# A change to a kernel

A Trainium2 kernel in raw Bass. Each change is traced through the code before it is run; then its result is given, and at the end why.

## The inputs

The reference program's inputs, by name, type and shape:

~~~text
x: float32 [8, 512, 256]
ctx_1024: float32 [8, 512, 256]
mask_Bx1xSxS2_ik1: int32 [8, 1, 512, 512]
mask_Bx1x1xS2_ff0: float32 [8, 1, 1, 512]
L0_xattn_Wv: float32 [256, 256]
L0_xattn_bv: float32 [256]
L0_xattn_Wk: float32 [256, 256]
L0_xattn_bk: float32 [256]
L0_xattn_Wq: float32 [256, 256]
L0_xattn_bq: float32 [256]
L0_xattn_Wo: float32 [256, 256]
L0_xattn_bo: float32 [256]
L0_ffn_W_router: float32 [256, 4]
L0_ffn_W1: float32 [4, 256, 1024]
L0_ffn_b1: float32 [4, 1024]
L0_ffn_Wo: float32 [1024, 256]
L0_ffn_bo: float32 [256]
L0_ffn_ln_gamma: float32 [256]
L0_ffn_ln_beta: float32 [256]
L1_xattn_ln_g: float32 [256]
L1_xattn_ln_b: float32 [256]
L1_xattn_w_in: float32 [1024, 256]
L1_xattn_wp_w1: float32 [128, 256]
L1_xattn_wp_b1: float32 [128]
L1_xattn_wp_ln_g: float32 [128]
L1_xattn_wp_ln_b: float32 [128]
L1_xattn_wp_w2: float32 [3, 128]
L1_xattn_wp_b2: float32 [3]
L1_xattn_w_out: float32 [256, 1024]
L1_xattn_b_out: float32 [256]
L1_ffn_gate_w: float32 [16, 256]
L1_ffn_up_w: float32 [16, 1024, 256]
L1_ffn_up_b: float32 [16, 1024]
L1_ffn_gw: float32 [16, 1024, 256]
L1_ffn_gb: float32 [16, 1024]
L1_ffn_down_w: float32 [16, 256, 1024]
L1_ffn_down_b: float32 [16, 256]
L1_ffn_sh_gate_w: float32 [512, 256]
L1_ffn_sh_up_w: float32 [512, 256]
L1_ffn_sh_down_w: float32 [256, 512]
L2_xattn_Wq: float32 [256, 256]
L2_xattn_bq: float32 [256]
L2_xattn_Wk: float32 [256, 256]
L2_xattn_bk: float32 [256]
L2_xattn_Wv: float32 [256, 256]
L2_xattn_bv: float32 [256]
L2_xattn_Wo: float32 [256, 256]
L2_xattn_bo: float32 [256]
L2_ffn_w1: float32 [256, 1024]
L2_ffn_b1: float32 [1024]
L2_ffn_w2: float32 [1024, 256]
L2_ffn_b2: float32 [256]
L3_xattn_Wq: float32 [256, 256]
L3_xattn_bq: float32 [256]
L3_xattn_Wkv: float32 [256, 512]
L3_xattn_bkv: float32 [512]
L3_xattn_Wp: float32 [256, 256]
L3_xattn_bp: float32 [256]
L3_ffn_Wg: float32 [256, 8]
L3_ffn_We: float32 [8, 256, 256]
L3_ffn_be: float32 [8, 256]
~~~

## The kernel

This version passes the check below. Parts that the changes do not touch are left out, as marked.

~~~python
from contextlib import ExitStack, contextmanager
import concourse.bass as bass
from concourse import mybir
from concourse.alu_op_type import AluOpType as ALU
ACT = mybir.ActivationFunctionType
F32 = mybir.dt.float32
BF16 = mybir.dt.bfloat16
F32R = mybir.dt.float32r
I32 = mybir.dt.int32
U32 = mybir.dt.uint32
AX_X = mybir.AxisListType.X
P = 128
B = 8
S = 512
D = 256
N_TOK = B * S
TB = S // P
NT = N_TOK // P
KD = D // P
# ... lines 20 to 23 left out
def batch_loop(nc, count, sems, build_body):
    with nc.Fori(0, count) as b:
        with nc.Block() as block:
            build_body(block, b)
        for s in sems:
            nc.sync.sem_clear(s)
        nc.all_engine_barrier()
# ... lines 31 to 34 left out
        def sem(name):
            taken.append(held.enter_context(nc.semaphore(prefix + name)))
            return taken[-1]
# ... lines 38 to 41 left out
def chained(eng, sem, base=0):
    count = [0]
# ... lines 44 to 47 left out
    link.count = lambda: count[0]
# ... lines 49 to 52 left out
        def _(sp):
            for tile, src in loads:
                sp.dma_start(tile, src).then_inc(done, 16)
            sp.wait_ge(done, 16 * len(loads))
# ... lines 57 to 60 left out
    sem = ctx.enter_context(stage_semaphores(nc, prefix))
# ... lines 62 to 71 left out
    f.sems = [f.var_ready, f.std_ready, f.xn_ready, f.xT_in_psum, f.xT_ready]
# ... lines 73 to 75 left out
        last = nc.vector.bn_stats(f.stats[:, t, :], tile_of(t))
    link(last)
    for t in range(TB):
        last = nc.vector.bn_aggr(f.meanvar[:, t, :], f.stats[:, t, :])
    link(last)
    nc.vector.tensor_scalar(f.var[:], f.meanvar[:, :, 1], eps, None, ALU.add).then_inc(f.var_ready, 1)
def ln_apply(nc, dve, link, f, tile_of, done=1):
# ... lines 83 to 99 left out
        sem = ctx.enter_context(stage_semaphores(nc, prefix + "ls_"))
# ... lines 101 to 108 left out
            def _(sp):
                for n, (src, _, _) in enumerate(items):
                    if n >= 2:
                        sp.wait_ge(low_done, n - 1)
                    sp.dma_start(part(n), src).then_inc(loaded[n % 2], 16)
            @block.scalar
            def _(act):
                for n, (_, high, _) in enumerate(items):
                    act.wait_ge(loaded[n % 2], 16 * (n // 2 + 1))
                    nc.scalar.copy(high, part(n)).then_inc(high_done, 1)
            @block.vector
            def _(dve):
                for n, (_, high, low) in enumerate(items):
                    dve.wait_ge(high_done, n + 1)
                    nc.vector.tensor_tensor(low, part(n), high.bitcast(F32), ALU.subtract).then_inc(low_done, 1)
                dve.wait_ge(low_done, len(items))
# ... lines 125 to 128 left out
        last = nc.tensor.matmul(out, wl, xh, start=False, stop=stop and n == len(pairs) - 1, **kw)
# ... lines 130 to 136 left out
    def __init__(self, nc, ctx, G, prefix, psT, buffers=2):
        sb = lambda n, s, d=F32: ctx.enter_context(nc.sbuf_tensor(prefix + n, s, d))
        sem = ctx.enter_context(stage_semaphores(nc, prefix + "f_"))
        self.nc, self.G, self.psT = nc, G, psT
# ... lines 141 to 150 left out
    def vector_norm(self, dve, n, b, first=False):
# ... lines 152 to 180 left out
    def tensor_turn(self, pe, n, first=False):
# ... lines 182 to 188 left out
    def parts(self, s, k, cols=slice(0, S)):
# ... lines 190 to 197 left out
        sem = ctx.enter_context(stage_semaphores(nc, "m3_"))
# ... lines 199 to 207 left out
        mx, z, rz = sb("mx", [P, TB]), sb("z", [P, TB]), sb("rz", [P, TB])
# ... lines 209 to 213 left out
        loaded, lower_set, set_up = sem("loaded"), sem("lower_set"), sem("set_up")
        logits_ready, shifted, exp_ready, y_ready, y_used, chain = (
            sem(n) for n in ("logits_ready", "shifted", "exp_ready", "y_ready", "y_used", "chain"))
# ... lines 217 to 295 left out
    sem = ctx.enter_context(stage_semaphores(nc, prefix + "bp_"))
    whole, high, rest = sb("bp_whole", [2, n]), sb("bp_high", [2, n], F32R), sb("bp_rest", [2, n])
    loaded, step = sem("loaded"), sem("step")
    with nc.Block() as block:
        @block.sync
        def _(sp):
            sp.dma_start(whole[:], vector.rearrange("(a n) -> a n", a=1).partition_broadcast(2)).then_inc(loaded, 16)
# ... lines 303 to 315 left out
        def _(pool):
            nc.gpsimd.memset(lower[:], 1.0).then_inc(lower_set, 1)
            pool.wait_ge(lower_set, 1)
            nc.gpsimd.affine_select(out=lower[:], in_=lower[:], compare_op=ALU.is_gt, fill=0.0, base=0,
                                    pattern=[[1, E], [-1, E]], channel_multiplier=0).then_inc(lower_set, 1)
            pool.wait_ge(lower_set, 2)
# ... lines 322 to 326 left out
        last = nc.vector.tensor_tensor(eq[:, t], rows, cols, ALU.is_equal)
    link(last)
    for t in range(TB):
        last = nc.vector.tensor_tensor(eq[:, t], eq[:, t], lower[:], ALU.mult)
# ... lines 331 to 333 left out
def moe_top1(nc, A, G):
    E, F = 4, 1024
    MF = F // P
    LOW_ROW = 32
    ROWS = LOW_ROW + E
    with ExitStack() as ctx:
        sb = lambda n, s, d=F32: ctx.enter_context(nc.sbuf_tensor("m0_" + n, s, d))
        psum = lambda n, s, d=F32: ctx.enter_context(nc.psum_tensor("m0_" + n, s, d))
        sem = ctx.enter_context(stage_semaphores(nc, "m0_"))
# ... lines 343 to 366 left out
        loaded, consts_set, set_up = sem("loaded"), sem("consts_set"), sem("set_up")
# ... lines 368 to 370 left out
        h_free, parts_free, y_taken, y_stats_done, y_stats_seen, y_var_ready, y_std_ready, chain, tail_chain = (
            sem(n) for n in ("h_free", "parts_free", "y_taken", "y_stats_done", "y_stats_seen", "y_var_ready", "y_std_ready",
                             "chain", "tail_chain"))
# ... lines 374 to 401 left out
            def _(pool):
                ones = y[0:E, 0].rearrange("p t d -> p (t d)")[:, 0:E * P].rearrange("p (e q) -> p e q", e=E)
                nc.gpsimd.memset(ones, 0.0).then_inc(consts_set, 1)
                pool.wait_ge(consts_set, 3)
                nc.gpsimd.affine_select(out=ones, in_=ones, compare_op=ALU.not_equal, fill=1.0, base=0,
                                        pattern=[[-1, E], [0, P]], channel_multiplier=1).then_inc(consts_set, 1)
# ... lines 408 to 588 left out
def pwl_ffn(nc, A, G):
    F = 1024
# ... lines 591 to 595 left out
    with ExitStack() as ctx:
        sb = lambda n, s, d=F32: ctx.enter_context(nc.sbuf_tensor("p2_" + n, s, d))
        psum = lambda n, s, d=F32: ctx.enter_context(nc.psum_tensor("p2_" + n, s, d))
        sem = ctx.enter_context(stage_semaphores(nc, "p2_"))
# ... lines 600 to 605 left out
        b1, b2, ones2 = sb("b1", [2, F], F32R), sb("b2", [2, D], F32R), sb("ones2", [2, S], F32R)
# ... lines 607 to 624 left out
            def _(dve):
                for tile, value in ((rounder, ROUNDER), (unrounder, -ROUNDER / Q), (knot0, -ROUNDER * KNOT),
                                    (knot1, KNOT - ROUNDER * KNOT)):
                    nc.vector.memset(tile[:], value).then_inc(consts_set, 1)
                dve.wait_ge(consts_set, 4)
        with nc.Block() as block:
            @block.tensor
            def _(pe):
                def hidden(number, m, s):
# ... lines 634 to 661 left out
            def _(act):
                act.sem_inc(psH_free, AHEAD)
                act.sem_inc(y_free, 1)
                def steps(number, m):
# ... lines 666 to 702 left out
            def _(pool):
                def fall(number, m):
                    pool.wait_ge(g_ready, number + 1)
                    pool.wait_ge(t_ready, number + 1)
                    nc.gpsimd.tensor_tensor(drop[:, m % 2, :], g0[:, m % 2, :], g1[:, m % 2, :], ALU.subtract).then_inc(drop_ready, 1)
                fall(0, 0)
                batches(pool, lambda b, u: [fall(b * MF + m + 1, (m + 1) % MF) for m in range(MF)])
# ... lines 710 to 753 left out
H = 16
DH = D // H
VW = DH + 1
VP = 32
# ... lines 758 to 772 stand in the diff
        sem = ctx.enter_context(stage_semaphores(nc, nm))
        psT, psK, psQ = psum("psT", [P, KD, S]), psum("psK", [P, KD, S]), psum("psQ", [P, KD, S])
        psV = psum("psV", [P, TB, D])
        f = Front(nc, ctx, G, nm, psT)
# ... lines 777 to 780 left out
        V = sb("V", [P, 2, TB, H, VP])
        kf, qf, rest_k, rest_q = (sb(n, [P, KD, S]) for n in ("kf", "qf", "rest_k", "rest_q"))
        kp, qp = sb("kp", [P, 2, 3, KD, S], BF16), sb("qp", [P, 2, 3, KD, S], BF16)
        loaded, set_up = sem("loaded"), sem("set_up")
        cT_loaded, v_stored, k_stored, q_stored = ([sem(n + "0"), sem(n + "1")] for n in ("cT_loaded", "v_stored", "k_stored", "q_stored"))
# ... lines 786 to 794 left out
            def _(sp):
                for tile, src in ((bq[:], w.bq), (bk[:], w.bk), (bv[:], bcast_row(w.bv))):
                    sp.dma_start(tile, src).then_inc(loaded, 16)
                sp.wait_ge(loaded, 48)
# ... lines 799 to 808 left out
        def rounds(eng, step):
# ... lines 810 to 812 left out
        with nc.Block() as block:
            @block.sync
            def _(sp):
                sp.dma_start(cT[:, 0], ctxT[:, :, 0:S]).then_inc(cT_loaded[0], 16)
                def store_parts(third, parts, dram, stored, b, u):
# ... lines 818 to 824 stand in the diff
                    sp.dma_start(cT[:, 1 - u], ctxT[:, :, bass.ds(((b + 1) % B) * S, S)]).then_inc(cT_loaded[1 - u], 16)
                    sp.wait_ge(v_taken, b + 2)
                    sp.sem_inc(seen, 1)
                    sp.dma_start(v_dram[bass.ds(b, 1)].rearrange("a t p c -> p (a t) c"), V[:, u].rearrange("p t h v -> p t (h v)")
                                 ).then_inc(v_stored[u], 16)
                    store_parts(k_third, kp, k_dram, k_stored, b, u)
                    store_parts(q_third, qp, q_dram, q_stored, b, u)
# ... lines 832 to 839 stand in the diff
                f.tensor_turn(pe, 0, first=True)
                def project(out, n, moving):
                    wh, wl = parts_of[n]
# ... lines 843 to 846 left out
                def step(b, u, i):
# ... lines 848 to 859 left out
                    project(psQ, "wq", lambda k: f.parts(u, k)).then_inc(q_in_psum, 1)
                    f.tensor_turn(pe, b + 1)
                rounds(pe, step)
            @block.scalar
            def _(act):
# ... lines 865 to 878 stand in the diff
                    last.then_inc(first, 1)
                f.scalar_roots(act, 0)
                context_high(0, 1)
# ... lines 882 to 894 left out
            def _(dve):
# ... lines 896 to 921 left out
                rounds(dve, step)
def attention(nc, A, G, nm, w, q_scale, hidden=None, added=None):
    mask_row = STACK
# ... lines 925 to 934 stand in the diff
        sb = lambda n, s, d=F32: ctx.enter_context(nc.sbuf_tensor(nm + n, s, d))
        psum = lambda n, s, d=F32: ctx.enter_context(nc.psum_tensor(nm + n, s, d))
        sem = ctx.enter_context(stage_semaphores(nc, nm))
        wo, bo = sb("wo", [P, KD, D]), sb("bo", [P, D])
        qs, ks = sb("qs", [P, PAIR, H, S], BF16), sb("ks", [P, PAIR, H, S], BF16)
        V = sb("V", [P, PAIR, TB, H, VP])
        mx = sb("mx", [P, PAIR, NG, GH, TB])
        nmx, nrest = sb("nmx", [P, TB, GH]), sb("nrest", [P, TB, GH])
        nparts = sb("nparts", [P, TB, 3, GH], BF16)
        npartsT = sb("npartsT", [3 * GH, S], BF16)
        pT = sb("pT", [P, 2, TB, S])
        oh = sb("oh", [P, GH, P])
        rden, oraw, on = sb("rden", [P, GH, TB]), sb("oraw", [P, GH, TB, VW]), sb("on", [P, TB, D])
        oT = sb("oT", [P, KD, S])
        psA = psum("psA", [P, 2, 2, S])
        psS = psum("psS", [P, 2, S])
        psO = psum("psO", [P, GH, P])
        psX = psum("psX", [P, S])
        loaded, set_up = sem("loaded"), sem("set_up")
        group_loaded = [[sem(f"group_loaded{p}{g}") for g in range(NG)] for p in range(PAIR)]
        max_stored = [[sem(f"max_stored{p}{g}") for g in range(NG)] for p in range(PAIR)]
        v_loaded = [sem("v_loaded0"), sem("v_loaded1")]
        a_ready, a_used, max_ready, s_ready, exp_done, head_done, pv_done, o_copied, oh_ready, on_ready = (
            sem(n) for n in ("a_ready", "a_used", "max_ready", "s_ready", "exp_done", "head_done", "pv_done", "o_copied",
# ... lines 959 to 977 stand in the diff
                         v_dram[bass.ds(b, 1)].rearrange("a t p c -> p (a t) c")).then_inc(v_loaded[par], 16)
        if added is not None:
            madd, mparts, mrest = sb("madd", [B, S]), sb("mparts", [B, 3, S], BF16), sb("mrest", [B, S])
            with nc.Block() as block:
                @block.sync
                def _(sp):
                    sp.dma_start(madd[:], added.rearrange("b x y s -> b (x y s)")).then_inc(loaded, 16)
                    sp.wait_ge(set_up, 1)
                    for i in range(3):
                        sp.dma_start(added_dram[i].rearrange("(b s) -> b s", b=B), mparts[:, i, :]).then_inc(loaded, 16)
                    sp.wait_ge(loaded, 16 * 6)
                @block.vector
                def _(dve):
                    link = chained(dve, chain)
                    dve.wait_ge(loaded, 16 * 3)
                    split_parts(nc, link, madd[:], [mparts[:, i, :] for i in range(3)], mrest[:]).then_inc(set_up, 1)
# ... lines 994 to 996 left out
        if hidden is not None:
            mask, maskT, score = hidden
            m_int = sb("m_int", [P, TB, S], I32)
            hide_q, hide_k = sb("hide_q", [P, PAIR, TB, S], BF16), sb("hide_k", [P, PAIR, TB, S], BF16)
# ... lines 1001 to 1004 left out
            score_bias = sb("score_bias", [P, 1])
            mask4 = mask.rearrange("b x (t p) s -> b p (x t) s", p=P)
            maskT4 = maskT.rearrange("b (t p) s -> b p t s", p=P)
        def load_mask(sp, which, b):
            sp.dma_start(m_int[:], which[bass.ds(b, 1)].rearrange("a p t s -> p (a t) s")).then_inc(mask_loaded, 16)
        def mask_by_query(link, par):
            link(nc.gpsimd.tensor_scalar(hide_q[:, par], m_int[:], 0.0, HIDDEN, ALU.is_equal, ALU.mult))
            return least_maximum(link, par)
        def least_maximum(link, par):
            src, n = hide_q[:, par], S // 2
            while n:
                link(nc.gpsimd.tensor_tensor(lower_half[:, :, 0:n], src[:, :, 0:n], src[:, :, n:2 * n], ALU.add))
                src, n = lower_half, n // 2
            link(nc.gpsimd.tensor_scalar(least[:, par], lower_half[:, :, 0], 0.0, HIDDEN, ALU.is_equal, ALU.mult))
            return nc.gpsimd.tensor_scalar(least[:, par], least[:, par], score, None, ALU.add)
        def mask_by_key(link, par):
            link(nc.gpsimd.tensor_scalar(is_hidden[:], m_int[:], 0.0, None, ALU.is_equal))
# ... lines 1022 to 1073 stand in the diff
                    last.then_inc(bias_added, 1)
# ... lines 1075 to 1087 stand in the diff
                    u, h = t // H, t % H
# ... lines 1089 to 1095 stand in the diff
                        q = 2 * half + j
                        last = nc.tensor.matmul(psA[:, n % 2, j, :], qs[0:max_row, par, h, q * P:(q + 1) * P],
                                                ks[0:max_row, par, h, :], start=True, stop=True)
                    last.then_inc(a_ready, 1)
                def exp_scores(t, kt):
# ... lines 1101 to 1126 stand in the diff
                        last.then_inc(pv_done, 1)
                def use_psX(what, n, k):
                    if k > 0:
                        pe.wait_ge(x_free, k)
# ... lines 1131 to 1142 stand in the diff
                        for q in range(TB):
                            last = nc.tensor.transpose(xb[0:3 * GH, q * P:(q + 1) * P], nparts[:, q, :, :], G.identb[:])
                    elif what == "heads":
                        pe.wait_ge(oh_ready, n + 1)
# ... lines 1147 to 1173 left out
            def _(act):
                for t in range(steps):
                    for what, n, k in at(t - 1, "sums", "max", "turn"):
                        act.wait_ge(x_full, k + 1)
                        if what == "sums":
                            nc.scalar.copy(usum[:, n % TB], psX[:, 0:H * VW].rearrange("p (h v) -> p h v", h=H)).then_inc(x_free, 1)
                        elif what == "turn":
                            e = nc.scalar.copy(oT[:, n % KD, :], psX[:])
                            e.then_inc(x_free, 1)
                            act.wait_ge(x_free, k + 1)
                            act.sem_inc(oT_ready, 1)
# ... lines 1185 to 1207 stand in the diff
                        if g > 0:
                            act.wait_ge(x_full, count[("heads", g - 1)] + 1)
                        nc.scalar.copy(oh[:], psO[:]).then_inc(o_copied, 1)
                        act.wait_ge(o_copied, g + 1)
                        act.sem_inc(oh_ready, 1)
                    if t < n_heads:
                        for kt in range(TB):
                            n = TB * t + kt
                            act.wait_ge(s_ready, n + 1)
                            if t >= 2 and kt == 0:
                                act.wait_ge(pv_done, t - 1)
# ... lines 1219 to 1227 stand in the diff
                def split_maxima(n):
                    par, g = a_par(n // NG), n % NG
                    if hidden is not None:
# ... lines 1231 to 1236 left out
                def take_output(n, k):
                    u, g = n // NG, n % NG
                    heads = slice(g * GH, (g + 1) * GH)
# ... lines 1240 to 1250 left out
                    nc.vector.tensor_tensor(on[:].rearrange("p q (h d) -> p h q d", h=H)[:, heads], oraw[:, :, :, 0:DH],
                                            rden[:].unsqueeze(3).to_broadcast([P, GH, TB, DH]), ALU.mult).then_inc(on_ready, 1)
                def add_out(n, k):
                    u, r = n // 2, n % 2
                    dve.wait_ge(bias_added, u + 1)
                    dve.wait_ge(x_full, k + 1)
                    tiles = G.X[:, bass.ds((first + u) * TB + 2 * r, 2), :]
# ... lines 1258 to 1263 stand in the diff
                    for what, n, k in at(t - 1, "heads", "out"):
                        (take_output if what == "heads" else add_out)(n, k)
# ... lines 1266 to 1273 stand in the diff
                            if hidden is None:
                                nc.vector.tensor_reduce(mx[:, par, h // GH, h % GH, 2 * half:2 * half + 2], psA[:, n % 2], AX_X,
                                                        ALU.max).then_inc(a_used, 1)
                            else:
# ... lines 1278 to 1282 left out
                                last.then_inc(a_used, 1)
                                dve.wait_ge(a_used, n + 1)
                        if h % GH == GH - 1:
# ... lines 1286 to 1331 stand in the diff
                for par in range(PAIR):
                    sp.wait_ge(v_loaded[par], (B // PAIR + 1) * 16)
                    for g in range(NG):
                        sp.wait_ge(group_loaded[par][g], (B // PAIR + 1) * 16 * LOADS)
                        sp.wait_ge(max_stored[par][g], (B // PAIR + 1 - par) * 48)
# ... lines 1337 to 1340 left out
def attention0(nc, A, G):
    w = AttentionWeights(*(A["L0_xattn_" + n] for n in ("Wq", "Wk", "Wv", "Wo", "bq", "bk", "bv", "bo")))
    scale = 1.0 / D**0.5
# ... lines 1344 to 1353 left out
LD = 128
# ... lines 1355 to 1359 left out
        sem = ctx.enter_context(stage_semaphores(nc, "l1_"))
# ... lines 1361 to 1372 left out
def cosine_sums(nc, A, G, z_dram, gsum):
    with ExitStack() as ctx:
        sb = lambda n, s, d=F32: ctx.enter_context(nc.sbuf_tensor("l1s_" + n, s, d))
        psum = lambda n, s, d=F32: ctx.enter_context(nc.psum_tensor("l1s_" + n, s, d))
        sem = ctx.enter_context(stage_semaphores(nc, "l1s_"))
# ... lines 1378 to 1383 left out
        loaded, set_up, cx_loaded = sem("loaded"), sem("set_up"), sem("cx_loaded")
        zq_ready, zk_ready, zT_in_psum, zT_ready = sem("zq_ready"), sem("zk_ready"), sem("zT_in_psum"), sem("zT_ready")
        sums_ready, z_stored, chain = sem("sums_ready"), sem("z_stored"), sem("chain")
        sems = [*f.sems, cx_loaded, zq_ready, zk_ready, zT_in_psum, zT_ready, sums_ready, z_stored, chain]
# ... lines 1388 to 1390 left out
            def _(dve):
                nc.vector.memset(gsum[:], 0.0).then_inc(set_up, 1)
                nc.vector.memset(ones[:], 1.0).then_inc(set_up, 1)
                dve.wait_ge(set_up, 2)
        ctx_rows = A["ctx_1024"].rearrange("b (t p) d -> b p t d", p=P)
        def body(block, b):
            cols = bass.ds(b * S, S)
            @block.sync
            def _(sp):
                sp.dma_start(cx[:], ctx_rows[bass.ds(b, 1)].rearrange("a p t d -> p (a t) d")).then_inc(cx_loaded, 16)
                for i in range(2):
                    sp.wait_ge(zT_ready, i + 1)
                    sp.dma_start(z_dram[i].rearrange("(k p) t -> p k t", p=P)[:, :, cols], zT[:, i]).then_inc(z_stored, 16)
                sp.wait_ge(z_stored, 32)
# ... lines 1405 to 1420 left out
            def _(act):
                for i in range(3):
                    ln_roots(nc, act, f, done=i + 1)
                for i in range(2):
                    act.wait_ge(zT_in_psum, i + 1)
                    nc.scalar.copy(zT[:, i], psT[:, i]).then_inc(zT_ready, 1)
# ... lines 1427 to 1455 left out
def cosine_weights(nc, A, G, win, gsum, coef, wwh):
    with ExitStack() as ctx:
        sb = lambda n, s, d=F32: ctx.enter_context(nc.sbuf_tensor("l1w_" + n, s, d))
        psum = lambda n, s, d=F32: ctx.enter_context(nc.psum_tensor("l1w_" + n, s, d))
        sem = ctx.enter_context(stage_semaphores(nc, "l1w_"))
# ... lines 1461 to 1465 left out
        w2, b2 = sb("w2", [LD, 3]), sb("b2", [LH, 3])
        norm, score, decorr = sb("norm", [LH, 1]), sb("score", [LH, 1]), sb("decorr", [LH, 1])
# ... lines 1468 to 1470 left out
        lo, mx, ex, z, rz, w = (sb(n, s) for n, s in (("lo", [LH, 3]), ("mx", [LH, 1]), ("ex", [LH, 3]), ("z", [LH, 1]),
                                                      ("rz", [LH, 1]), ("w", [LH, 3])))
# ... lines 1473 to 1477 left out
        loaded, step, chain = sem("loaded"), sem("step"), sem("chain")
# ... lines 1479 to 1574 left out
def cosine_apply(nc, A, G, z_dram, win, wout, bout, coef, wwh):
    KW = LD + 1
    with ExitStack() as ctx:
        sb = lambda n, s, d=F32: ctx.enter_context(nc.sbuf_tensor("l1a_" + n, s, d))
        psum = lambda n, s, d=F32: ctx.enter_context(nc.psum_tensor("l1a_" + n, s, d))
        sem = ctx.enter_context(stage_semaphores(nc, "l1a_"))
# ... lines 1581 to 1594 left out
        chain, set_up = sem("chain"), sem("set_up")
        sems = [*z_loaded, f_in_psum, f_taken, nsq_ready, norm_ready, kh_ready, qh_ready, kv_in_psum, kv_ready, g_in_psum,
                g_taken, gm_in_psum, gm_ready, q_in_psum, q_taken, ratioT_in_psum, ratioT_ready, y_ready, y_taken, chain]
        with nc.Block() as block:
            @block.vector
            def _(dve):
                nc.vector.memset(rm[:], 0.0).then_inc(set_up, 1)
                dve.wait_ge(set_up, 1)
# ... lines 1603 to 1606 left out
            def _(sp):
                for i in range(2):
                    sp.dma_start(zT[:, i], z_dram[i].rearrange("(k p) t -> p k t", p=P)[:, :, bass.ds(b * S, S)]
                                 ).then_inc(z_loaded[i], 16)
                for i in range(2):
                    sp.wait_ge(z_loaded[i], 16)
# ... lines 1613 to 1734 left out
CE = 16
# ... lines 1736 to 1739 left out
SB = 4
# ... lines 1741 to 1753 left out
def shared_expert(nc, A, G, rows_dram, sT_dram, x_dram):
    MF = SHF // P
    with ExitStack() as ctx:
        sb = lambda n, s, d=F32: ctx.enter_context(nc.sbuf_tensor("sh_" + n, s, d))
        psum = lambda n, s, d=F32: ctx.enter_context(nc.psum_tensor("sh_" + n, s, d))
        sem = ctx.enter_context(stage_semaphores(nc, "sh_"))
# ... lines 1760 to 1766 left out
        score, scoreT = sb("score", [P, TB, CE]), sb("scoreT", [CE, S])
# ... lines 1768 to 1900 left out
        sem = ctx.enter_context(stage_semaphores(nc, "ch_"))
# ... lines 1902 to 1904 left out
        count = sb("count", [P, 1])
# ... lines 1906 to 1917 left out
        psC, psS, psI = psum("psC", [P, S]), psum("psS", [P, NT, CE]), psum("psI", [P, CE, 2 * SB])
        loaded, iotas, set_up, chain = sem("loaded"), sem("iotas"), sem("set_up"), sem("chain")
# ... lines 1920 to 1923 left out
            def _(sp):
                chunks = sT_dram.rearrange("e (c s) -> c e s", s=S)
                for c in range(CHUNKS):
                    sp.dma_start(s128[c * CE:(c + 1) * CE, :], chunks[c]).then_inc(loaded, 16)
                sp.dma_start(s16[:], sT_dram).then_inc(loaded, 16)
                sp.wait_ge(loaded, 16 * (CHUNKS + 1))
            @block.gpsimd
            def _(pool):
                nc.gpsimd.iota(same_i[:], [[-1, P]], base=P, channel_multiplier=1).then_inc(iotas, 1)
                nc.gpsimd.iota(iota_i[:], [[1, P]], base=0, channel_multiplier=0).then_inc(iotas, 1)
                nc.gpsimd.iota(part_i[:], [[0, 1]], base=0, channel_multiplier=1).then_inc(iotas, 1)
                pool.wait_ge(iotas, 3)
# ... lines 1936 to 1963 left out
            def _(pe):
                for n in range(PASS):
                    pe.wait_ge(counted, n + 1)
                    nc.tensor.matmul(psC[:, 0:1], same[:], count[:], start=True, stop=True).then_inc(summed, 1)
# ... lines 1968 to 1995 left out
            def _(pe):
                nc.tensor.matmul(psI[:].rearrange("p e j -> p (e j)"), zeros[:], zeros[:], start=True, stop=True)
                pe.wait_ge(slot_ready, 1)
                for c in range(NT):
                    last = nc.tensor.transpose(psS[:, c, :], rank[:, c * P:(c + 1) * P], G.ident[0:CE, 0:CE])
                last.then_inc(slotT_ready, 1)
# ... lines 2002 to 2006 left out
            def _(dve):
                for n in range(ROUND):
                    if n >= 2:
                        dve.wait_ge(hot_used, n - 1)
                    where = slot_p[:, bass.ds(i * ROUND + n, 1), :].rearrange("p a e -> p (a e)").unsqueeze(2).to_broadcast([P, CE, P])
                    nc.vector.tensor_tensor(hot_p[:, n % 2], where, iota_p[:].unsqueeze(1).to_broadcast([P, CE, P]),
                                            ALU.is_equal).then_inc(hot_ready, 1)
# ... lines 2014 to 2024 left out
            def _(dve):
                nc.vector.tensor_scalar(token[:], psI[:, :, SB:], float(P), None, ALU.mult).then_inc(index_ready, 1)
                dve.wait_ge(index_ready, 1)
                nc.vector.tensor_tensor(index[:], token[:], psI[:, :, 0:SB], ALU.add).then_inc(index_ready, 1)
                dve.wait_ge(index_ready, 2)
# ... lines 2030 to 2037 left out
        sem = ctx.enter_context(stage_semaphores(nc, "ex_"))
# ... lines 2039 to 2054 left out
        gathered, added = G.gathered, G.added
# ... lines 2056 to 2253 left out
        sem = lambda n: ctx.enter_context(nc.semaphore(n))
        G = Shared()
        G.X = sb("X", [P, NT, D])
        G.ident = sb("ident", [P, P])
        G.identb = sb("identb", [P, P], BF16)
        G.gathered, G.added = [sem("gathered0"), sem("gathered1")], sem("added")
        x_loaded, ident_set, stored = sem("x_loaded"), sem("ident_set"), sem("stored")
# ... lines 2261 to 2264 left out
            def _(sp):
                sp.dma_start(G.X[:], x_dram).then_inc(x_loaded, 16)
                sp.wait_ge(x_loaded, 16)
# ... lines 2268 to 2280 left out
            def _(sp):
                sp.dma_start(out_dram, G.X[:]).then_inc(stored, 16)
                sp.wait_ge(stored, 16)
# ... lines 2284 to 2315 left out
~~~

## The check

Each version is built for the chip and then run in the instruction-level simulator with its race detector on. The run must end, and the outputs must be finite and agree with the reference within bounds. A version can fail by a data race, a semaphore race, a deadlock, NaN or inf, wrong values, a read of memory that it has not written, or a refusal by the build. The simulator fills memory that was never written with NaN and refuses most reads of bytes that still belong to an earlier tile.

## Change 1, to the kernel above

~~~diff
--- before.py
+++ after.py
@@ -758,15 +758,18 @@
 GH = 4
 NG = H // GH
 HIDDEN = -1e30
-Q_PARTS = (0, 0, 1, 1, 0, 2)
-K_PARTS = (0, 1, 0, 1, 2, 0)
+Q_PARTS = (0, 0, 0, 1, 1, 2)
+K_PARTS = (0, 1, 2, 0, 1, 0)
+RUNS = ((0, 3), (3, 2), (5, 1))
 STACK = len(Q_PARTS) * DH
+TWO_ONES = 1.0 + 127.0 / 2**16
 def split_parts(nc, link, src, parts, rest):
     link(nc.vector.tensor_copy(parts[0], src))
     link(nc.vector.tensor_tensor(rest, src, parts[0], ALU.subtract))
     link(nc.vector.tensor_copy(parts[1], rest))
     return nc.vector.tensor_tensor(parts[2], rest, parts[1], ALU.subtract)
 def attention_projections(nc, A, G, nm, q_dram, k_dram, v_dram, w, q_scale):
+    STORES = 3 * KD * 16
     with ExitStack() as ctx:
         sb = lambda n, s, d=F32: ctx.enter_context(nc.sbuf_tensor(nm + n, s, d))
         psum = lambda n, s, d=F32: ctx.enter_context(nc.psum_tensor(nm + n, s, d))
@@ -818,7 +821,9 @@
                     sp.wait_ge(third, b + 1)
                     sp.sem_inc(seen, 1)
                     for n in range(3):
-                        sp.dma_start(dram[n].rearrange("(k p) t -> p k t", p=P)[:, :, bass.ds(b * S, S)], parts[:, u, n]).then_inc(stored[u], 16)
+                        for k in range(KD):
+                            heads = dram[n, bass.ds(b, 1), :, k * P // DH:(k + 1) * P // DH, :]
+                            sp.dma_start(heads.rearrange("a d h t -> (a h) d t"), parts[:, u, n, k, :]).then_inc(stored[u], 16)
                 def step(b, u, i):
                     sp.wait_ge(cT_low, b + 1)
                     sp.sem_inc(seen, 1)
@@ -832,8 +837,8 @@
                 rounds(sp, step)
                 for u in range(2):
                     sp.wait_ge(v_stored[u], (B // 2 + 1) * 16)
-                    sp.wait_ge(k_stored[u], (B // 2 + 1) * 48)
-                    sp.wait_ge(q_stored[u], (B // 2 + 1) * 48)
+                    sp.wait_ge(k_stored[u], (B // 2 + 1) * STORES)
+                    sp.wait_ge(q_stored[u], (B // 2 + 1) * STORES)
                     sp.wait_ge(cT_loaded[u], (B // 2 + 1 - u) * 16)
             @block.tensor
             def _(pe):
@@ -865,14 +870,14 @@
                 act.sem_inc(k_first, 1)
                 act.sem_inc(q_first, 1)
                 for u in range(2):
-                    act.sem_inc(k_stored[u], 48)
-                    act.sem_inc(q_stored[u], 48)
+                    act.sem_inc(k_stored[u], STORES)
+                    act.sem_inc(q_stored[u], STORES)
                 def context_high(u, n):
                     act.wait_ge(cT_loaded[u], n * 16)
                     nc.scalar.copy(cT_h[:, u], cT[:, u]).then_inc(cT_high, 1)
                 def first_part(in_psum, stored, ps, whole, parts, bias, scale, first, b, u, i):
                     act.wait_ge(in_psum, b + 1)
-                    act.wait_ge(stored[u], i * 48 + 48)
+                    act.wait_ge(stored[u], i * STORES + STORES)
                     for m in range(KD):
                         nc.scalar.activation(whole[:, m, :], ps[:, m, :], ACT.Identity, bias=bias[:, m:m + 1], scale=scale)
                         last = nc.scalar.activation(parts[:, u, 0, m, :], ps[:, m, :], ACT.Identity, bias=bias[:, m:m + 1], scale=scale)
@@ -925,10 +930,11 @@
     max_row = STACK + (3 if added is not None else 0)
     ROWS = max_row + 3
     PAIR = 2
-    LOADS = 2 * len(Q_PARTS) + (added is not None)
+    LONG = 4
+    LOADS = 2 * len(RUNS) + (added is not None)
     with ExitStack() as ctx:
-        q_dram = nc.dram_tensor(nm + "q_parts", [3, D, N_TOK], BF16).ap()
-        k_dram = nc.dram_tensor(nm + "k_parts", [3, D, N_TOK], BF16).ap()
+        q_dram = nc.dram_tensor(nm + "q_parts", [3, B, DH, H, S], BF16).ap()
+        k_dram = nc.dram_tensor(nm + "k_parts", [3, B, DH, H, S], BF16).ap()
         v_dram = nc.dram_tensor(nm + "v", [B, TB, P, H * VP], F32).ap()
         added_dram = nc.dram_tensor(nm + "added_parts", [3, N_TOK], BF16).ap()
         attention_projections(nc, A, G, nm + "p_", q_dram, k_dram, v_dram, w, q_scale)
@@ -959,19 +965,22 @@
                              "oh_ready", "on_ready"))
         x_full, x_free, oT_ready, bias_added, chain, e0_ready = (
             sem(n) for n in ("x_full", "x_free", "oT_ready", "bias_added", "chain", "e0_ready"))
+        turned_out = sem("turned_out")
         mask_loaded, mask_done, pool_chain = sem("mask_loaded"), sem("mask_done"), sem("pool_chain")
         sems = [a_ready, a_used, max_ready, s_ready, exp_done, head_done, pv_done, o_copied, oh_ready, on_ready, x_full,
-                x_free, oT_ready, bias_added, chain, e0_ready, mask_loaded, mask_done, pool_chain]
+                x_free, oT_ready, bias_added, chain, e0_ready, turned_out, mask_loaded, mask_done, pool_chain]
         load_weights(nc, [(wo[:], w.Wo.rearrange("(k p) d -> p k d", p=P)), (bo[:], bcast_row(w.bo))], loaded)
-        def load_group(sp, par, g, b):
-            heads = slice(g * GH, (g + 1) * GH)
-            for stack, dram, which in ((qs, q_dram, Q_PARTS), (ks, k_dram, K_PARTS)):
-                for r, part in enumerate(which):
-                    src = dram[part, g * GH * DH:(g + 1) * GH * DH, :].rearrange("(h d) t -> d h t", d=DH)
-                    sp.dma_start(stack[r * DH:(r + 1) * DH, par, heads, :], src[:, :, bass.ds(b * S, S)]
+        def load_stacks(sp, par, g, count, b):
+            heads = slice(g * GH, (g + count) * GH)
+            for first, run in RUNS:
+                part = Q_PARTS[first]
+                for stack, src in ((qs, q_dram[part:part + 1, bass.ds(b, 1), :, heads, :].rearrange("r a d h t -> r (a d) (h t)")
+                                    .to_broadcast([run, DH, count * GH * S])),
+                                   (ks, k_dram[0:run, bass.ds(b, 1), :, heads, :].rearrange("r a d h t -> r (a d) (h t)"))):
+                    sp.dma_start(stack[first * DH:(first + run) * DH, par, heads, :].rearrange("p h t -> p (h t)"), src
                                  ).then_inc(group_loaded[par][g], 16)
             if added is not None:
-                src = added_dram[:, bass.ds(b * S, S)].unsqueeze(1).to_broadcast([3, GH, S])
+                src = added_dram[:, bass.ds(b * S, S)].unsqueeze(1).to_broadcast([3, count * GH, S])
                 sp.dma_start(ks[mask_row:mask_row + 3, par, heads, :], src).then_inc(group_loaded[par][g], 16)
         def load_values(sp, par, b):
             sp.dma_start(V[:, par].rearrange("p t h v -> p t (h v)"),
@@ -1022,52 +1031,89 @@
             return nc.gpsimd.tensor_scalar(hide_k[:, par], is_hidden[:], HIDDEN, None, ALU.mult)
         def uses_of(body):
             found = []
-            for g in range(NG * (PAIR if body else 1)):
+            for g in range(NG * (LONG if body else 1)):
                 found.append((4 * g + 4, "max", g))
                 if body:
                     found.append((4 * g + 5, "heads", g))
             if body:
-                for u in range(PAIR):
+                for u in range(LONG):
                     if hidden is not None:
                         found += [(H * u + 1 + q, "sums", TB * u + q) for q in range(TB)]
                     found += [(H * u + 18 + k, "turn", KD * u + k) for k in range(KD)]
                     found += [(H * u + 22 + r, "out", 2 * u + r) for r in range(2)]
             return sorted(found)
         def program(block, i, body):
-            uses = uses_of(body)
-            count = {(what, n): k for k, (_, what, n) in enumerate(uses)}
-            n_heads = H * (PAIR if body else 1)
-            steps = max(s for s, _, _ in uses) + 2
-            first = i * PAIR
+            steps_of_psX = uses_of(body)
+            count = {(what, n): k for k, (_, what, n) in enumerate(steps_of_psX)}
+            n_heads = H * (LONG if body else 1)
+            steps = max(s for s, _, _ in steps_of_psX) + 2
+            first = i * LONG
             def a_par(u):
-                return (1 - u) if body else 0
+                return (u + 1) % PAIR if body else 0
+            def uses(u):
+                return i * (LONG // PAIR) + u // PAIR + 1 if body else 1
             def at(step, *whats):
-                return [(what, n, k) for k, (s, what, n) in enumerate(uses) if s == step and what in whats]
+                return [(what, n, k) for k, (s, what, n) in enumerate(steps_of_psX) if s == step and what in whats]
+            def store_maxima(sp, par, g, n):
+                sp.wait_ge(turned_out, n + 1)
+                for r in range(3):
+                    sp.dma_start(qs[max_row + r:max_row + r + 1, par, g * GH:(g + 1) * GH, :],
+                                 npartsT[r * GH:(r + 1) * GH, :]).then_inc(max_stored[par][g], 16)
             @block.sync
             def _(sp):
                 if not body:
+                    if added is not None:
+                        sp.wait_ge(set_up, 2)
+                    for par in range(PAIR):
+                        load_stacks(sp, par, 0, NG, par)
+                        if hidden is not None and par == 0:
+                            load_mask(sp, mask4, 0)
+                        load_values(sp, par, par)
+                    for par in range(PAIR):
+                        sp.wait_ge(group_loaded[par][0], 16 * LOADS)
+                        for g in range(1, NG):
+                            sp.sem_inc(group_loaded[par][g], 16 * LOADS)
+                        if hidden is not None:
+                            sp.wait_ge(mask_done, par + 1)
+                            load_mask(sp, (maskT4, mask4)[par], par)
+                    for g in range(NG):
+                        store_maxima(sp, 0, g, g)
+                    for g in range(NG):
+                        sp.wait_ge(max_stored[0][g], 48)
                     return
                 if hidden is not None:
                     load_mask(sp, maskT4, (first + 1) % B)
-                for u in range(PAIR):
+                for u in range(LONG):
                     b2 = (first + u + 2) % B
                     for g in range(NG):
                         sp.wait_ge(head_done, u * H + (g + 1) * GH)
-                        load_group(sp, u, g, b2)
+                        load_stacks(sp, u % PAIR, g, 1, b2)
                         if hidden is not None and g == 0:
                             sp.wait_ge(mask_done, 2 * u + 1)
                             load_mask(sp, mask4, b2)
-                        if hidden is not None and g == 2 and u == 0:
+                        if hidden is not None and g == 2 and u < LONG - 1:
                             sp.wait_ge(mask_done, 2 * u + 2)
                             load_mask(sp, maskT4, b2)
+                        store_maxima(sp, a_par(u), g, u * NG + g)
                     sp.wait_ge(pv_done, (u + 1) * H)
-                    load_values(sp, u, b2)
+                    load_values(sp, u % PAIR, b2)
             @block.gpsimd
             def _(pool):
+                link = chained(pool, pool_chain)
                 if not body:
+                    nc.gpsimd.memset(ks[STACK:P].bitcast(F32), TWO_ONES).then_inc(set_up, 1)
+                    if hidden is not None:
+                        pool.wait_ge(set_up, 1)
+                        nc.gpsimd.memset(score_bias[:], score)
+                        pool.wait_ge(mask_loaded, 16)
+                        mask_by_query(link, 0).then_inc(mask_done, 1)
+                        pool.wait_ge(mask_loaded, 32)
+                        mask_by_key(link, 0).then_inc(mask_done, 1)
+                        pool.wait_ge(mask_loaded, 48)
+                        mask_by_query(link, 1).then_inc(mask_done, 1)
+                        pool.wait_ge(mask_done, 3)
                     return
-                link = chained(pool, pool_chain)
-                for u in range(PAIR):
+                for u in range(LONG):
                     for t in range(TB):
                         tile = G.X[:, (first + u) * TB + t, :]
                         last = nc.gpsimd.tensor_tensor(tile, tile, bo[:], ALU.add)
@@ -1075,13 +1121,13 @@
                     if hidden is not None:
                         pool.wait_ge(mask_loaded, 16 * (2 * u + 1))
                         pool.wait_ge(x_free, count[("sums", TB * u + TB - 1)] + 1)
-                        mask_by_key(link, 1 - u).then_inc(mask_done, 1)
+                        mask_by_key(link, a_par(u)).then_inc(mask_done, 1)
                         pool.wait_ge(mask_loaded, 16 * (2 * u + 2))
-                        if u == 1:
-                            pool.wait_ge(a_used, 2 * H)
-                        mask_by_query(link, u).then_inc(mask_done, 1)
+                        if u > 0:
+                            pool.wait_ge(a_used, 2 * H * u)
+                        mask_by_query(link, u % PAIR).then_inc(mask_done, 1)
                 if hidden is not None:
-                    pool.wait_ge(mask_done, 4)
+                    pool.wait_ge(mask_done, 2 * LONG)
             @block.tensor
             def _(pe):
                 def maxima_scores(t, half):
@@ -1089,7 +1135,7 @@
                     par, n = a_par(u), 2 * t + half
                     if half == 0 and h % GH == 0:
                         g = h // GH
-                        pe.wait_ge(group_loaded[par][g], (i + 1 + u) * (16 * LOADS) if body else 16 * LOADS)
+                        pe.wait_ge(group_loaded[par][g], uses(u + 1) * (16 * LOADS))
                     if n >= 2:
                         pe.wait_ge(a_used, n - 1)
                     for j in range(2):
@@ -1101,26 +1147,26 @@
                     u, h = t // H, t % H
                     n = TB * t + kt
                     if kt == 0 and h % GH == 0:
-                        pe.wait_ge(max_stored[u][h // GH], (i + 1) * 48)
+                        pe.wait_ge(max_stored[u % PAIR][h // GH], uses(u) * 48)
                     if n >= 2:
                         pe.wait_ge(exp_done, n - 1)
                     if hidden is not None:
-                        if t == H and kt == 0:
-                            pe.wait_ge(mask_done, 1)
-                        nc.tensor.matmul(psS[:, n % 2, :], G.identb[:], hide_k[:, u, kt, :], start=True, stop=False)
-                    nc.tensor.matmul(psS[:, n % 2, :], ks[0:ROWS, u, h, kt * P:(kt + 1) * P], qs[0:ROWS, u, h, :],
+                        if u > 0 and h == 0 and kt == 0:
+                            pe.wait_ge(mask_done, 2 * u - 1)
+                        nc.tensor.matmul(psS[:, n % 2, :], G.identb[:], hide_k[:, u % PAIR, kt, :], start=True, stop=False)
+                    nc.tensor.matmul(psS[:, n % 2, :], ks[0:ROWS, u % PAIR, h, kt * P:(kt + 1) * P], qs[0:ROWS, u % PAIR, h, :],
                                      start=(hidden is None), stop=True).then_inc(s_ready, 1)
                 def values(t, kts):
                     u, h = t // H, t % H
                     for kt in kts:
                         if kt == 0:
                             if h == 0:
-                                pe.wait_ge(v_loaded[u], (i + 1) * 16)
+                                pe.wait_ge(v_loaded[u % PAIR], uses(u) * 16)
                             if h % GH == 0 and t >= GH:
                                 pe.wait_ge(o_copied, t // GH)
                         pe.wait_ge(exp_done, TB * t + kt + 1)
                         for q in range(TB):
-                            last = nc.tensor.matmul(psO[q * VP:(q + 1) * VP, h % GH, :], V[:, u, kt, h, :],
+                            last = nc.tensor.matmul(psO[q * VP:(q + 1) * VP, h % GH, :], V[:, u % PAIR, kt, h, :],
                                                     pT[:, t % 2, kt, q * P:(q + 1) * P], start=(kt == 0), stop=(kt == TB - 1),
                                                     skip_group_check=True)
                     if kts[-1] == TB - 1:
@@ -1131,12 +1177,12 @@
                     if what == "sums":
                         u, q = n // TB, n % TB
                         if q == 0:
-                            pe.wait_ge(v_loaded[u], (i + 1) * 16)
-                            if u == 1:
-                                pe.wait_ge(mask_done, 1)
+                            pe.wait_ge(v_loaded[u % PAIR], uses(u) * 16)
+                            if u > 0:
+                                pe.wait_ge(mask_done, 2 * u - 1)
                         for kt in range(TB):
                             last = nc.tensor.matmul(psX[:, 0:H * VW], is_hidden[:, kt, q * P:(q + 1) * P],
-                                                    V[:, u, kt, :, 0:VW], start=(kt == 0), stop=(kt == TB - 1))
+                                                    V[:, u % PAIR, kt, :, 0:VW], start=(kt == 0), stop=(kt == TB - 1))
                     elif what == "max":
                         pe.wait_ge(max_ready, n + 1)
                         xb = psX[:].bitcast(BF16)
@@ -1185,23 +1231,21 @@
                         else:
                             g, par = n % NG, a_par(n // NG)
                             if n == 0 and body:
-                                act.wait_ge(max_stored[0][NG - 1], (i + 1) * 48)
+                                act.wait_ge(max_stored[0][NG - 1], uses(0) * 48)
                             if n > 0:
                                 pg, pp = (n - 1) % NG, a_par((n - 1) // NG)
-                                rounds = (i + 1 + (1 if pp == 0 else 0)) if body else 1
-                                act.wait_ge(max_stored[pp][pg], rounds * 48)
+                                act.wait_ge(max_stored[pp][pg], uses((n - 1) // NG + 1) * 48)
                             nc.scalar.copy(npartsT[:], psX[:].bitcast(BF16)[0:3 * GH, 0:S]).then_inc(x_free, 1)
                             act.wait_ge(x_free, k + 1)
-                            for r in range(3):
-                                act.dma_start(qs[max_row + r:max_row + r + 1, par, g * GH:(g + 1) * GH, :],
-                                              npartsT[r * GH:(r + 1) * GH, :]).then_inc(max_stored[par][g], 16)
+                            act.sem_inc(turned_out, 1)
                     if not body:
                         continue
                     if hidden is not None and t % H == 1 and t < n_heads:
-                        if t > H:
-                            act.wait_ge(on_ready, NG - 1)
-                            act.wait_ge(max_ready, NG)
-                        nc.scalar.activation(e0_of(t // H), mx[:, t // H], ACT.Exp, bias=score_bias[:], scale=-1.0).then_inc(e0_ready, 1)
+                        u = t // H
+                        if u > 0:
+                            act.wait_ge(on_ready, NG * u - 1)
+                            act.wait_ge(max_ready, NG * u)
+                        nc.scalar.activation(e0_of(u), mx[:, u % PAIR], ACT.Exp, bias=score_bias[:], scale=-1.0).then_inc(e0_ready, 1)
                     if t % GH == 1 and GH < t <= n_heads + 1:
                         g = t // GH - 1
                         act.wait_ge(pv_done, (g + 1) * GH)
@@ -1219,9 +1263,6 @@
                             nc.scalar.activation(pT[:, t % 2, kt, :], psS[:, n % 2, :], ACT.Exp).then_inc(exp_done, 1)
                         act.wait_ge(exp_done, TB * (t + 1))
                         act.sem_inc(head_done, 1)
-                if not body:
-                    for g in range(NG):
-                        act.wait_ge(max_stored[0][g], 48)
             @block.vector
             def _(dve):
                 link = chained(dve, chain)
@@ -1258,6 +1299,11 @@
                     nc.vector.tensor_tensor(tiles, tiles, psX[:].rearrange("p (q d) -> p q d", q=2), ALU.add).then_inc(x_free, 1)
                     if r == 1:
                         dve.wait_ge(x_free, k + 1)
+                if not body:
+                    if added is not None:
+                        nc.vector.memset(qs[STACK:P].bitcast(F32), TWO_ONES).then_inc(set_up, 1)
+                    if hidden is not None:
+                        dve.wait_ge(mask_done, 1)
                 for t in range(steps):
                     if t % GH == 0 and GH <= t <= n_heads:
                         split_maxima(t // GH - 1)
@@ -1266,8 +1312,8 @@
                     if t < n_heads:
                         u, h = t // H, t % H
                         par = a_par(u)
-                        if hidden is not None and u == 1 and h == 0:
-                            dve.wait_ge(mask_done, 2)
+                        if hidden is not None and u > 0 and h == 0:
+                            dve.wait_ge(mask_done, 2 * u)
                         for half in range(2):
                             n = 2 * t + half
                             dve.wait_ge(a_ready, n + 1)
@@ -1286,46 +1332,14 @@
                             dve.wait_ge(a_used, 2 * t + 2)
         if hidden is not None:
             e0_both = sb("e0_both", [P, PAIR, NG, GH, TB])
-            e0_of = lambda u: e0_both[:, u]
+            e0_of = lambda u: e0_both[:, u % PAIR]
             scored = sb("scored2", [P, 2, S], BF16)
-        with nc.Block() as block:
-            @block.sync
-            def _(sp):
-                sp.wait_ge(set_up, 2)
-                for par in range(PAIR):
-                    load_values(sp, par, par)
-                    for g in range(NG):
-                        load_group(sp, par, g, par)
-                if hidden is not None:
-                    for n, (which, b) in enumerate(((maskT4, 0), (mask4, 0), (mask4, 1))):
-                        if n > 0:
-                            sp.wait_ge(mask_done, n)
-                        load_mask(sp, which, b)
-            @block.gpsimd
-            def _(pool):
-                if hidden is not None:
-                    link = chained(pool, pool_chain)
-                    nc.gpsimd.memset(score_bias[:], score)
-                    pool.wait_ge(mask_loaded, 16)
-                    mask_by_key(link, 0).then_inc(mask_done, 1)
-                    pool.wait_ge(mask_loaded, 32)
-                    mask_by_query(link, 0).then_inc(mask_done, 1)
-                    pool.wait_ge(mask_loaded, 48)
-                    mask_by_query(link, 1).then_inc(mask_done, 1)
-                    pool.wait_ge(mask_done, 3)
-            @block.vector
-            def _(dve):
-                nc.vector.memset(qs[STACK:P], 1.0).then_inc(set_up, 1)
-                nc.vector.memset(ks[STACK:P], 1.0).then_inc(set_up, 1)
-        for s in (mask_loaded, mask_done, pool_chain):
-            nc.sync.sem_clear(s)
-        nc.all_engine_barrier()
         with nc.Block() as block:
             program(block, 0, body=False)
         for s in sems:
             nc.sync.sem_clear(s)
         nc.all_engine_barrier()
-        batch_loop(nc, B // PAIR, sems, lambda block, i: program(block, i, body=True))
+        batch_loop(nc, B // LONG, sems, lambda block, i: program(block, i, body=True))
         with nc.Block() as block:
             @block.sync
             def _(sp):
~~~

### Trace

**Step 1. Hunks in order.**
- Constants: the part tables are reordered; `RUNS` and `TWO_ONES` are new.
- Projections: six stores per round into a new DRAM layout; 48 becomes `STORES`.
- Attention head: `LONG = 4`, new `LOADS`, `q_dram`/`k_dram` as `[3, B, DH, H, S]`.
- `turned_out` is new; `load_group` becomes `load_stacks`.
- `program`: `uses(u)`, a new `a_par`, four batches per trip; maxima stores move from ACT to SP.
- The setup block is folded into the `body=False` program; memsets move to Pool and Vector.
- PE, ACT and DVE take `u % PAIR` indices and new thresholds.
- Trip count is now `B // LONG` = 2.

**Step 2. Part tables.** Do the runs reproduce the tables? (0,3): Q part 0, K parts 0,1,2. (3,2): Q part 1, K 0,1. (5,1): Q part 2, K 0. All six pairs match and are the old set. Rows `first*16` to `(first+run)*16` cover 0..95. DMAs per call: 3 runs × 2 stacks, plus one with `added`, which equals `LOADS`.

**Step 3. DRAM layout.** The store takes `dram[n, ds(b,1), :, 8k:8k+8, :]`, shape [1,16,8,512], as `(a h) d t`, i.e. [8,16,512]. The source is [128,512], with partition p = 16h + d in the block, so order agrees. The load reads [run,16,count·4·512] into [16·run, count·4·512]: destination row r·16+d receives dimension d, of part r for `ks` and of the run's one Q part for `qs`. The ranks differ, but the older maxima store likewise pairs [1,4,512] with [4,512]. Grouping `(a h)` joins nonadjacent axes, with a of size 1; whether the builder objects is not printed. The SBUF side steps partitions in dim 0 only, as the Trainium skill's DMA rules demand.

**Step 4. `STORES`.** 3 × KD(2) × 16 = 96. ACT seeds 96; `i*96+96` is 96 at i=0 (the seed) and 192 at i=1 (six stores). At the end (4+1)·96 = 480 = seed plus four rounds per u. The vector's own waits in lines 896 to 921 are left out.

**Step 5. `TWO_ONES`.** bf16 1.0 is 0x3F80, so the word 0x3F803F80 has mantissa 0x3F80 = 16256 = 127·128; divided by 2^23 that is 127/2^16. Exact. The operand starts at partition 96 with 32 rows, SBUF, legal for Pool and Vector.

**Step 6. Is a row of `qs` now left unwritten?** The `qs` memset runs only with `added`. Without it max_row = 96 and ROWS = 99: maxima read `qs[0:96]`, all loaded; exp scores read rows 96..98, written by `store_maxima`. With it rows 96..98 need ones, and the memset supplies them; rows 99..101 come from the store. `ks` is always set to ones, with rows 96..98 overwritten under `added`. Every row read has a writer.

**Step 7. Memset against loads.** With `added`, SP waits `set_up` 2 while Pool and Vector each add 1. That is exact if the count starts at 0, but the mask split earlier added 1. Lines 994 to 996 are left out. `chain` is also reused from base 0 after that split, so a reset of it must stand there, and under the old text a start of 1 would have let the `ks` mask load pass after only the first memset. A start at 0 is the consistent reading. Without `added`, the loads touch rows 0..95 and the Pool memset 96..127: disjoint. Pool's `wait_ge(set_up, 1)` then has one incrementer.

**Step 8. Prologue run.** All heads count on `group_loaded[par][0]`; after waiting for 16·LOADS, SP adds the same to groups 1..3. PE waits uses = 1, so each group is released after its data. Masks: `mask4` 0 (16), after `mask_done` 1 `maskT4` 0 (32), after 2 `mask4` 1 (48). Pool runs query 0, key 0, query 1 in that order, and DVE waits `mask_done` 1 before reading `hide_q[0]`. SP then stores maxima g after `turned_out` g+1; ACT for n>0 waits 48 on group n-1 before rewriting `npartsT`. No cycle.

**Step 9. Loads and stores over trips.** PE's maxima wait uses(u+1): i=0, u=0: par 1, 1; u=1: par 0, 2; u=2: par 1, 2; u=3: par 0, 3. At i=1, u=0: par 1, 3. Loads of each par: prologue, then two per trip, giving counts 1, 2, 3, 4, 5 as required.
`max_stored` for exp, uses(u): u=0 par 0: 1 (prologue); u=1 par 1: 1; u=2 par 0: 2; u=3 par 1: 2; next trip u=0 par 0: 3. Stores to par 0 are prologue, u=1, u=3: 3. Final totals are 5 and 4, matching `(B // PAIR + 1 - par) * 48`. The ACT guard for n=0 is uses(0): 1, then 3. Correct.

**Step 10. Can SP, now serial, deadlock?** At (u,g), with g' = 4u+g, it waits `head_done` 4(g'+1), ACT step t = 4g'+3, then `turned_out` g'+1, ACT t = 4g'+5. ACT at 4g'+5 wants store g'-1, whose requirements end at ACT t = 4g'+1. Mask waits: at g=0 `mask_done` 2u+1 needs `sums` freed at ACT t = 16u+5; ACT next wants store 4u at t = 16u+9. At g=2 `mask_done` 2u+2 needs the load issued at g=0 and `a_used` 32u, long past. Values wait on `pv_done`, whose consumer is two batches later. Every edge points backwards.

**Step 11. Reuse hazards.** `store_maxima` at u writes `qs[a_par(u)]`, last read by batch u-1, before `head_done` of u. `by_key` at u rewrites `hide_k[a_par(u)]` and `is_hidden` after PE's sums of u, which follow batch u-1's scores in TensorE program order. `by_query` at u rewrites `hide_q[u%2]` after `a_used` 32u; it also rewrites `least[u%2]`, which `split_maxima(4u-1)` may read after that count. Does anything order them? Pool also waited on `x_free` of the sums at step 16u+4, and the max use at step 16u precedes it on `psX`, behind `max_ready`. That closes it. `e0` for u=2 waits `on_ready` 7 and `max_ready` 8: the old readers and the maxima of u-1 are done. `take_output`'s wait on `e0_ready` lies in left-out lines.

**Step 12. Mask counts, last batch.** Mask loads: 1 + (2+2+2+1) = 8; u=3 consumes 7 and 8; `mask_done` ends at 8 = `2 * LONG`. `turned_out` is in `sems`, and SP waits for its sixteenth before the clear.

**Step 13. Weighing.** No fault follows from the printed lines. What remains is the builder's view of `(a h)` and the reset before `set_up` 2. The riskiest new access is SP's read of `npartsT` against ACT's next copy, closed by `act.wait_ge(max_stored[pp][pg], uses((n - 1) // NG + 1) * 48)`. The forecast is that the version passes.

Verdict before the run: it passes the check (chance of passing: 80 in 100).

### Result

The version passed the check.

## Why change 1 passed

A near version failed with a semaphore race:

~~~text
SemaphoreRace: Pool (I-21855) waits for semaphore $193 a3_set_up >= 1, which can be met by Pool (I-21594) (incremented it to 1) and also by DVE (I-21742) (incremented it to 2): on hardware the wait may pass after either.
~~~

From that version to this one:

~~~diff
--- before.py
+++ after.py
@@ -1103,6 +1103,6 @@
                 if not body:
                     nc.gpsimd.memset(ks[STACK:P].bitcast(F32), TWO_ONES).then_inc(set_up, 1)
-                    pool.wait_ge(set_up, 1)
                     if hidden is not None:
+                        pool.wait_ge(set_up, 1)
                         nc.gpsimd.memset(score_bias[:], score)
                         pool.wait_ge(mask_loaded, 16)
~~~

The fragile place is the new prologue's semaphore `set_up`, which two engines now raise. Pool always issues `nc.gpsimd.memset(ks[STACK:P].bitcast(F32), TWO_ONES).then_inc(set_up, 1)`. Vector issues its `qs` memset with `.then_inc(set_up, 1)` only under `if added is not None:`.

The rule is the message's own: a wait that either of two unordered increments can meet is a semaphore race. In the near version `pool.wait_ge(set_up, 1)` stood outside the `hidden` test. For `a3_`, I-21855 could be met by Pool's I-21594 (to 1) or DVE's I-21742 (to 2). The DVE increment shows that `added` was given there, and the ungated wait was issued all the same.

This version moves the wait under `if hidden is not None:`. The pass fits `hidden` and `added` never being given together, so that Vector's increment is absent wherever the wait runs; the callers are not printed. Where `added` is given, `sp.wait_ge(set_up, 2)` needs both increments, so neither alone can meet it.

In the near version with `hidden` absent, no printed Pool instruction followed the wait in that branch, so harm on a chip looks unlikely; not run.

The trace in hindsight. The forecast was right. Step 7 decided it: SP's 2 is exact, and without `added` Pool's wait "then has one incrementer". It did not name `if hidden is not None:` as the line that keeps that wait out of the `added` case, and did not ask whether both arguments can be given.

Recounted: `STORES` 96 and 480, stores 5 and 4, mask loads 8, `mask_done` 8.

Step 7 also inferred a reset in left-out lines; the message's "incremented it to 1" and "to 2" confirm a start at 0. Step 3's doubt about `(a h)` is settled by the build. Step 11 left `e0_ready` to unprinted lines, and step 4 the vector's waits; the pass found no fault there.

To carry over. When setup memsets move to two engines that raise one semaphore, list per option which increments run, and check that, at every lower-threshold wait, each increment it does not count is ordered after the wait or after the increments it counts.
